# A change to a kernel

A Trainium2 kernel in Tile for eight cores. Each change is traced through the code before it is run; then its result is given, and at the end why.

## The reference

~~~python
import numpy as np
import jax
import jax.numpy as jnp
def _softmax(x, axis=-1):
    return jax.nn.softmax(x, axis=axis)
def _gelu(x):
    return jax.nn.gelu(x, approximate=True)
def _silu(x):
    return jax.nn.silu(x)
def _sigmoid(x):
    return jax.nn.sigmoid(x)
def _layernorm(x, axis=-1, eps=1e-05):
    m = jnp.mean(x, axis=axis, keepdims=True)
    v = jnp.var(x, axis=axis, keepdims=True)
    return (x - m) / jnp.sqrt(v + eps)
def _scatter_add(tgt, idx, src, axis=0):
    return tgt.at[idx].add(src)
def _segment_sum(src, seg, n):
    return jax.ops.segment_sum(src, seg, n)
kernel_name = 'mk_rec_standalone_d1_rec_r8_a2f685'
def setup_float32(seed: int=0):
    np.random.seed(seed)
    _w = jnp.asarray
    def _rec_inputs():
        import jax
        import jax.numpy as jnp
        _rk = jax.random.key(0)
        r_entity_idxs = jax.random.bernoulli(jax.random.fold_in(_rk, 1), 0.5, (1024, 12500)).astype(jnp.float32)
        return r_entity_idxs
    r_entity_idxs = _rec_inputs()
    def _L0_rec_setup():
        import jax, jax.numpy as jnp
        import numpy as np
        BATCH = 256
        N_ENTITIES = 12500
        LATENT = 128
        key = jax.random.key(0)
        k1, k2 = jax.random.split(key)
        entity_idxs = jax.random.randint(k1, (BATCH, N_ENTITIES), 0, 2).astype(jnp.float32)
        W = jax.random.normal(k2, (LATENT, N_ENTITIES), dtype=jnp.float32) * (1.0 / np.sqrt(N_ENTITIES))
        return {'entity_idxs': entity_idxs, 'W': W}
    _L0_rec_all = _L0_rec_setup()
    _L0_rec_in = {k: v for k, v in _L0_rec_all.items() if k in ('W',)}
    del _L0_rec_all
    return {'r_entity_idxs': r_entity_idxs, 'L0_rec_W': _L0_rec_in['W']}
def reference_float32(r_entity_idxs, L0_rec_W):
    import jax
    import jax.numpy as jnp
    def _L0_rec_ref(entity_idxs, W):
        import jax, jax.numpy as jnp
        import numpy as np
        BATCH = 256
        N_ENTITIES = 12500
        LATENT = 128
        entities = jnp.einsum('be,le->bl', entity_idxs, W)
        s = jnp.sum(entity_idxs, axis=1)
        s_safe = jnp.where(s != 0, s, 1.0)
        scale = jnp.where(s != 0, 1.0 / s_safe, 1.0)
        return entities * scale[:, None]
    y = _L0_rec_ref(r_entity_idxs, L0_rec_W)
    return y
_drawn_inputs = setup_float32
def setup_float32(seed=0):
    import zlib
    import numpy as np
    out = dict(_drawn_inputs(seed))
    spreads = {}
    factors = {}
    for name, (base, spread) in spreads.items():
        noise = np.random.default_rng([zlib.crc32(name.encode()), seed]).standard_normal(out[name].shape)
        drawn = base * np.exp(spread * noise) if base else spread * noise
        out[name] = jnp.asarray(drawn.astype(out[name].dtype))
    for name, factor in factors.items():
        out[name] = (out[name] * factor).astype(out[name].dtype)
    return out
def setup_inputs():
    return {k: jnp.asarray(v).astype(jnp.bfloat16) for k, v in setup_float32(0).items()}
def reference(**inputs):
    out = reference_float32(**{k: v.astype(jnp.float32) for k, v in inputs.items()})
    return jax.tree.map(lambda v: v.astype(jnp.bfloat16), out)
~~~

## The kernel

This version passes the check below.

~~~python
import concourse.bass as bass
from concourse import mybir
from concourse.libnrt import ArmIdentity
from concourse.masks import make_identity
from concourse.replica_groups import get_dma_mask_from_physical
BF = mybir.dt.bfloat16
F32 = mybir.dt.float32
U32 = mybir.dt.uint32
ALU = mybir.AluOpType
P = 128
E = 12500
CE = 1536
G = CE // 4
NB = 8
CB = G // 64
REM0 = 8 * CE
REM = E - REM0
LOADS = [(0, 4), (4, 8), (12, 4), (16, 4), (20, 4), (24, 4), (28, 4)]
POOL = {3: (2, 3), 4: (3,)}
NQ = 4
R1 = 5
R2 = NB - R1
HL = 64
TURN = (1, 0, 2, 3)
LEFT = {0: 7, 6: 5, 7: 6, **{k + 1: k for k in range(R1)}}
GROUPS = [list(range(8))]
PE_, ACT_, POOL_, SP_, DVE_ = (
    mybir.EngineType.PE,
    mybir.EngineType.Activation,
    mybir.EngineType.Pool,
    mybir.EngineType.SP,
    mybir.EngineType.DVE,
)
def input_shard_spec():
    return {}
def kernel(tc, ins, outs):
    nc = tc.nc
    x, w, out = ins["r_entity_idxs"], ins["L0_rec_W"], outs[0]
    phys_of = {a.logical: a.pa for a in (ArmIdentity(k, n=128) for k in range(128))}
    def mask(src, dst):
        return get_dma_mask_from_physical(phys_of[src].phys, phys_of[dst].phys)
    def units(dst, ranks):
        return sum(mask(dst - dst % 8 + q, dst).bit_count() for q in ranks)
    with (
        tc.tile_pool(name="sb", bufs=1) as sb,
        tc.tile_pool(name="ps", bufs=1, space=bass.MemoryType.PSUM) as ps,
        tc.manual_schedule(engines={PE_, ACT_, DVE_, POOL_, SP_}),
    ):
        ident = sb.tile([P, P], BF, name="ident")
        wst = sb.tile([P, 4, G], BF, name="wst")
        wtr = sb.tile([P, CB, P], U32, name="wtr")
        wt1 = sb.tile([P, CB, 2, 129], BF, name="wt1")
        xst = [
            sb.tile([P, n, G], BF, name=f"xst{h0}") for h0, n in LOADS
        ]
        def staged(k):
            for t, (h0, n) in zip(xst, LOADS):
                if h0 <= 4 * k < h0 + n:
                    return t[:].rearrange("p (h u) e -> p u h e", h=4)[:, k - h0 // 4]
        xtr = [sb.tile([P, CB, P], U32, name=f"xtr{k}") for k in range(NB)]
        xl = sb.tile([P, 256], BF, name="xl")
        wl = sb.tile([P, 256], BF, name="wl")
        xlt = sb.tile([P, 2, P], BF, name="xlt")
        wlt = sb.tile([P, 2, 129], BF, name="wlt")
        part = [sb.tile([P, 130], BF, name=f"part{k}") for k in range(R1)]
        recv1 = sb.tile([P, 9, 130], BF, name="recv1")
        recv2 = sb.tile([P, R2 - 1, 9, 130], BF, name="recv2")
        r7 = sb.tile([P, 2, 9, HL], BF, name="r7")
        got7 = sb.tile([P, 130], BF, name="got7")
        s7 = sb.tile([P, 9], F32, name="s7")
        ygat = sb.tile([P, NQ, P], BF, name="ygat")
        y1 = sb.tile([P, P], BF, name="y1")
        y2 = sb.tile([P, NB - NQ, P], BF, name="y2")
        gate = sb.tile([P, 2], BF, name="gate")
        small = sb.tile([P, 4, 2, 4], F32, name="small")
        part += [recv2[:, k, 7, :] for k in range(R2 - 1)]
        nc.vector.memset(wt1[:, :, :, 128:129], 1.0)
        nc.vector.memset(wlt[:, :, 128:129], 1.0)
        def rows(k, cols):
            if k < NQ:
                v = x[: NQ * P, cols].rearrange("(i h t) e -> t i h e", h=4, t=NQ)
                return v[TURN[k]]
            first = k - k % 2
            v = x[first * P : (first + 2) * P, cols]
            return v.rearrange("(h i t) e -> t i h e", h=4, t=2)[k % 2]
        def load_piece(eng, r, k, j, h):
            eng.dma_start(
                out=xst[j][:, 4 * k + h - LOADS[j][0], :],
                in_=rows(k, slice(r * CE, (r + 1) * CE))[:, h, :].rearrange(
                    "i (g e) -> g i e", g=4
                ),
            )
        def load(eng, r, dst, src, groups=range(4)):
            for g in groups:
                c = r * CE + g * G
                eng.dma_start(
                    out=dst[32 * g : 32 * g + 32, :, :],
                    in_=src(slice(c, c + G)),
                )
        def load_block(eng, r, j, groups=range(4)):
            load(eng, r, xst[j][:], lambda c: rows(LOADS[j][0] // 4, c), groups)
        def load_left(eng, k):
            v = rows(k, slice(E - 256, E))
            eng.dma_start(out=xl[:], in_=v.rearrange("i h e -> h i e"))
        def pair(cols):
            return x[: NQ * P, cols].rearrange("(i s u) e -> u i s e", s=8, u=2)[0]
        for arm in tc.SwitchCoreId([SP_, POOL_], n=128):
            r = arm.logical % 8
            for h in range(LOADS[0][1]):
                load_piece(nc.gpsimd, r, 0, 0, h)
            load_left(nc.gpsimd, LEFT[r])
            nc.gpsimd.dma_start(out=wl[:], in_=w[:, E - 256 : E])
            load(nc.sync, r, wst[:], lambda c: w[:, c].rearrange("(h i) e -> i h e", i=32))
            for j in range(1, len(LOADS) - 2):
                h0, n = LOADS[j]
                if n == 8:
                    load(nc.sync, r, xst[j][:], pair)
                else:
                    load_block(nc.sync, r, j, [g for g in range(4) if g not in POOL.get(j, ())])
            for h in range(4):
                load_piece(nc.sync, r, NB - 2, len(LOADS) - 2, h)
            for h in (1, 3):
                load_piece(nc.sync, r, NB - 1, len(LOADS) - 1, h)
        make_identity(nc, ident[:])
        def turn(dst, src, c0, c1):
            nc.vector.transpose(
                out=dst[:, c0:c1, :].rearrange("p c (h i) -> p h c i", i=32),
                in_=src[:, :, 64 * c0 : 64 * c1].bitcast(U32),
            )
        for c in range(0, CB, 2):
            turn(wtr[:], wst[:], c, c + 2)
            nc.scalar.copy(
                out=wt1[:, c : c + 2, :, 0:128].rearrange("p c t l -> p c l t"),
                in_=wtr[:, c : c + 2, :].bitcast(BF).rearrange("p c (l t) -> p c l t", t=2),
            )
        def keep_busy(acc, n):
            for _ in range(n):
                nc.tensor.matmul(
                    acc[:],
                    lhsT=wtr[:, CB - 1, 0:64].bitcast(BF),
                    rhs=wtr[:, CB - 2 : CB, :].bitcast(BF).rearrange("p c e -> p (c e)"),
                    start=True,
                    stop=True,
                )
        def evac(dst, acc):
            nc.scalar.copy(out=dst[:, 0:128], in_=acc[:, 0:128])
            nc.scalar.copy(out=dst.bitcast(F32)[:, 64:65], in_=acc[:, 128:129])
        def turns(k, sizes=(4,), cuts=((0, CB),)):
            t, h = staged(k), 0
            for q, n in enumerate(sizes):
                for c0, c1 in cuts if q == len(sizes) - 1 else [(0, CB)]:
                    turn(xtr[k][:, :, 32 * h : 32 * (h + n)], t[:, h : h + n, :], c0, c1)
                h += n
        def product(k, acc, l0=0, l1=129):
            xb = xtr[k][:].bitcast(BF).rearrange("p c (b t) -> p c t b", t=2)
            for c in range(CB):
                for t in range(2):
                    nc.tensor.matmul(
                        acc[:, 0 : l1 - l0],
                        lhsT=xb[:, c, t, :],
                        rhs=wt1[:, c, t, l0:l1],
                        start=(c == 0 and t == 0),
                        stop=(c == CB - 1 and t == 1),
                    )
        sizes = [128, REM - 128]
        accr = ps.tile([P, 512], F32, name="accr")
        tp = accr[:, 256:512].bitcast(BF).rearrange("p (q j e) -> p q j e", q=2, j=2)
        def left_turn():
            o = 256 - REM
            for q, sz in enumerate(sizes):
                for j, t in enumerate((xl, wl)):
                    nc.tensor.transpose(
                        tp[0:sz, q, j, :], t[:, o + q * P : o + q * P + sz], ident[:]
                    )
        def left_copy():
            for q, sz in enumerate(sizes):
                nc.scalar.copy(out=xlt[0:sz, q, :], in_=tp[0:sz, q, 0, :])
                nc.scalar.copy(out=wlt[0:sz, q, 0:128], in_=tp[0:sz, q, 1, :])
        def left():
            for q, sz in enumerate(sizes):
                nc.tensor.matmul(
                    accr[:, 0:129],
                    lhsT=xlt[0:sz, q, :],
                    rhs=wlt[0:sz, q, :],
                    start=q == 0,
                    stop=q == 1,
                )
            nc.scalar.copy(out=recv1[:, 8, :].bitcast(F32)[:, 64:65], in_=accr[:, 128:129])
            nc.scalar.copy(out=s7[:, 8:9], in_=accr[:, 128:129])
            evac(got7[:], accr)
            for b in range(2):
                nc.scalar.copy(out=r7[:, b, 8, :], in_=accr[:, HL * b : HL * b + HL])
        def fold(acc, srcs, n=P):
            for j, s in enumerate(srcs):
                nc.tensor.matmul(
                    acc[:, 0:n],
                    lhsT=ident[:],
                    rhs=s,
                    start=False,
                    stop=j == len(srcs) - 1,
                    skip_group_check=True,
                )
        def sums(got):
            return got.bitcast(F32)[..., 64]
        def divisor(sm, parts):
            nc.vector.reduce_sum(out=sm[:, :, 0], in_=parts, axis=mybir.AxisListType.X)
            nc.vector.scalar_tensor_tensor(
                out=sm[:, :, 1],
                in0=sm[:, :, 0],
                scalar=0.0,
                in1=sm[:, :, 0],
                op0=ALU.is_equal,
                op1=ALU.add,
            )
            nc.vector.reciprocal(out=sm[:, :, 2], in_=sm[:, :, 1])
        with tc.collective(
            replica_groups=GROUPS, shared_outs=[recv1[:], recv2[:], r7[:], s7[:], ygat[:], y2[:, 0, :]], sems=8
        ) as cc:
            s1, s3, own, s6, s7all, s7near, *s7far = cc.sems
            sent = [0] * 128
            def push(me, to, dst, src, sem):
                pa = phys_of[to]
                m = mask(me, to)
                sent[me] += m.bit_count()
                cc.remote_dma(
                    dst,
                    src,
                    remote_sem=sem,
                    local_sem=own,
                    dma_engine_mask=m,
                    pid=pa.pnc,
                    routing_id=pa.rid,
                )
            acc = [
                ps.tile([P, 512], F32, name=f"acc{k}", tag="acc", bufs=2)
                if k < R1
                else ps.tile([P, 512], F32, name=f"acc{k}")
                for k in range(NB)
            ]
            acc7 = [ps.tile([P, 512], F32, name="acc7b"), acc[NB - 1]]
            def row_block(k):
                if k:
                    turns(k)
                else:
                    turns(k, (1, 1, 1, 1), ((0, CB // 2), (CB // 2, CB)))
                product(k, acc[k])
                evac(part[k][:] if k < R1 else part[k], acc[k])
            def to_reducer(me, k):
                if me % 8 == k + 1:
                    nc.gpsimd.tensor_copy(recv1[:, k + 1, :], part[k][:])
                else:
                    push(me, me - me % 8 + k + 1, recv1[:, me % 8, :], part[k][:], s1)
            def peers(r):
                return [q for q in range(8) if q != r]
            keep_busy(acc[NB - 1], 4)
            row_block(0)
            row_block(1)
            for arm in tc.SwitchCoreId([POOL_], n=128):
                for j, groups in POOL.items():
                    load_block(nc.gpsimd, arm.logical % 8, j, groups)
                nc.gpsimd.tensor_copy(gate[:], part[1][:, 0:2])
                for h in (0, 2):
                    load_piece(nc.gpsimd, arm.logical % 8, NB - 1, len(LOADS) - 1, h)
            row_block(2)
            left_turn()
            row_block(3)
            left_copy()
            row_block(4)
            left()
            row_block(5)
            turns(6, (2, 2))
            product(6, acc[6])
            evac(part[6], acc[6])
            turns(7, (2, 2), ((0, 2), (2, 4), (4, CB)))
            product(7, acc7[1], HL, 129)
            product(7, acc7[0], 0, HL)
            nc.scalar.copy(out=s7[:, 7:8], in_=acc7[1][:, HL : HL + 1])
            for b in (1, 0):
                nc.scalar.copy(out=r7[:, b, 7, :], in_=acc7[b][:, 0:HL])
            def store(eng, k0, n, src):
                dst = out[k0 * P : (k0 + n) * P, :]
                eng.dma_start(
                    out=dst.rearrange("(i h t) l -> h i (t l)", h=4, t=n)
                    if k0 < NQ
                    else dst.rearrange("(p t) l -> p t l", t=n),
                    in_=src,
                )
            for arm in tc.SwitchCoreId([PE_, ACT_, DVE_, POOL_, SP_], n=128):
                me, r = arm.logical, arm.logical % 8
                base = me - r
                for k in (4, 0, 1, 2, 3, 5, 6):
                    if k < R1:
                        to_reducer(me, k)
                    elif r:
                        sem = s6 if k == 6 else s1
                        if LEFT[r] == k:
                            push(me, base, recv2[:, k - R1, 8, :], got7[:], sem)
                        push(me, base, recv2[:, k - R1, r - 1, :], part[k], sem)
                if r:
                    push(me, base, s7[:, r - 1 : r], s7[:, 7:8], s7all)
                    for b in (1, 0):
                        push(
                            me,
                            base,
                            r7[:, b, r - 1, :],
                            r7[:, b, 7, :],
                            s7far[b] if r > 3 else s7near,
                        )
                if 1 <= r <= R1:
                    cc.wait_inc(s1, units(me, peers(r)), acquire=[recv1[:, 0:8, :]])
                    sm = small[:, 0, 0:1, :]
                    divisor(sm, sums(recv1[:].rearrange("p (n r) e -> p n r e", n=1)))
                    fold(accr, [recv1[:, j, 0:128] for j in range(8)])
                    nc.scalar.mul(y1[:], accr[:, 0:128], sm[:, 0, 2:3])
                    push(
                        me, base, ygat[:, TURN[r - 1], :] if r <= NQ else y2[:, 0, :], y1[:], s3
                    )
                if not r:
                    got = [recv2[:, 0, 0:7, :], recv2[:, 0, 8, :]]
                    cc.wait_inc(s1, units(me, peers(0) + [6]), acquire=got)
                    fold(acc[5], [recv2[:, 0, j, 0:128] for j in (8, *range(7))])
                    sm = small[:, 0, 0:1, :]
                    divisor(sm, sums(recv2[:, 0:1]))
                    nc.scalar.mul(y2[:, 1, :], acc[5][:, 0:128], sm[:, 0, 2:3])
                    got = [recv2[:, 1, 0:7, :], recv2[:, 1, 8, :]]
                    cc.wait_inc(s6, units(me, peers(0) + [7]), acquire=got)
                    fold(acc[6], [recv2[:, 1, j, 0:128] for j in (8, *range(7))])
                    sm = small[:, 1, 0:1, :]
                    divisor(sm, sums(recv2[:, 1:2]))
                    nc.scalar.mul(y2[:, 2, :], acc[6][:, 0:128], sm[:, 0, 2:3])
                    cc.wait_inc(s7all, units(me, peers(0)), acquire=[s7[:, 0:7]])
                    sm = small[:, 2, 0:1, :]
                    divisor(sm, s7[:].rearrange("p (n r) -> p n r", n=1))
                    cc.wait_inc(s7near, 2 * units(me, [1, 2, 3]), acquire=[r7[:, :, 0:3, :]])
                    for b in (1, 0):
                        fold(acc7[b], [r7[:, b, j, :] for j in (8, 0, 1, 2)], HL)
                    for b in (1, 0):
                        cc.wait_inc(s7far[b], units(me, [4, 5, 6, 7]), acquire=[r7[:, b, 3:7, :]])
                        fold(acc7[b], [r7[:, b, j, :] for j in range(3, 7)], HL)
                    nc.scalar.mul(y2[:, 3, HL:P], acc7[1][:, 0:HL], sm[:, 0, 2:3])
                    nc.vector.tensor_scalar_mul(y2[:, 3, 0:HL], acc7[0][:, 0:HL], sm[:, 0, 2:3])
                    cc.wait_inc(s3, units(me, range(1, R1 + 1)), acquire=[ygat[:], y2[:, 0, :]])
                    store(nc.sync, 0, NQ, ygat[:])
                    store(nc.gpsimd, NQ, 2, y2[:, 0:2, :])
                    store(nc.sync, NQ + 2, 2, y2[:, 2:4, :])
                cc.wait_inc(own, sent[me], block_collective=True)
~~~

## The check

Each version is built for the chip and then run in the instruction-level simulator with its race detector on. The run must end, and the outputs must be finite and agree with the reference within bounds. A version can fail by a data race, a semaphore race, a deadlock, NaN or inf, wrong values, a read of memory that it has not written, or a refusal by the build. The simulator fills memory that was never written with NaN and refuses most reads of bytes that still belong to an earlier tile. Tile gives a tile its slot at its first write; tiles of one tag take their slots in the order in which the code first writes them, while other ready work may be reordered; a deadlock over slots is found when the kernel is built.

## Change 1, to the kernel above

~~~diff
--- before.py
+++ after.py
@@ -16,12 +16,11 @@
 REM0 = 8 * CE
 REM = E - REM0
 LOADS = [(0, 4), (4, 8), (12, 4), (16, 4), (20, 4), (24, 4), (28, 4)]
-POOL = {3: (2, 3), 4: (3,)}
-NQ = 4
+POOL = {3: (2, 3), 4: (2, 3)}
+QUADS = ((1, 0, 2, 5), (3, 4, 6, 7))
 R1 = 5
 R2 = NB - R1
 HL = 64
-TURN = (1, 0, 2, 3)
 LEFT = {0: 7, 6: 5, 7: 6, **{k + 1: k for k in range(R1)}}
 GROUPS = [list(range(8))]
 PE_, ACT_, POOL_, SP_, DVE_ = (
@@ -68,21 +67,19 @@
         r7 = sb.tile([P, 2, 9, HL], BF, name="r7")
         got7 = sb.tile([P, 130], BF, name="got7")
         s7 = sb.tile([P, 9], F32, name="s7")
-        ygat = sb.tile([P, NQ, P], BF, name="ygat")
+        y = [sb.tile([P, 4, P], BF, name=f"yq{q}") for q in range(2)]
         y1 = sb.tile([P, P], BF, name="y1")
-        y2 = sb.tile([P, NB - NQ, P], BF, name="y2")
         gate = sb.tile([P, 2], BF, name="gate")
         small = sb.tile([P, 4, 2, 4], F32, name="small")
         part += [recv2[:, k, 7, :] for k in range(R2 - 1)]
         nc.vector.memset(wt1[:, :, :, 128:129], 1.0)
         nc.vector.memset(wlt[:, :, 128:129], 1.0)
+        def place(k):
+            return next((q, b.index(k)) for q, b in enumerate(QUADS) if k in b)
         def rows(k, cols):
-            if k < NQ:
-                v = x[: NQ * P, cols].rearrange("(i h t) e -> t i h e", h=4, t=NQ)
-                return v[TURN[k]]
-            first = k - k % 2
-            v = x[first * P : (first + 2) * P, cols]
-            return v.rearrange("(h i t) e -> t i h e", h=4, t=2)[k % 2]
+            q, t = place(k)
+            v = x[4 * q * P : 4 * (q + 1) * P, cols]
+            return v.rearrange("(i h t) e -> t i h e", h=4, t=4)[t]
         def load_piece(eng, r, k, j, h):
             eng.dma_start(
                 out=xst[j][:, 4 * k + h - LOADS[j][0], :],
@@ -100,10 +97,11 @@
         def load_block(eng, r, j, groups=range(4)):
             load(eng, r, xst[j][:], lambda c: rows(LOADS[j][0] // 4, c), groups)
         def load_left(eng, k):
-            v = rows(k, slice(E - 256, E))
-            eng.dma_start(out=xl[:], in_=v.rearrange("i h e -> h i e"))
+            q, t = place(k)
+            v = x[4 * q * P : 4 * (q + 1) * P, E - 256 : E]
+            eng.dma_start(out=xl[:], in_=v.rearrange("(p t) e -> t p e", t=4)[t])
         def pair(cols):
-            return x[: NQ * P, cols].rearrange("(i s u) e -> u i s e", s=8, u=2)[0]
+            return x[: 4 * P, cols].rearrange("(i s u) e -> u i s e", s=8, u=2)[0]
         for arm in tc.SwitchCoreId([SP_, POOL_], n=128):
             r = arm.logical % 8
             for h in range(LOADS[0][1]):
@@ -124,11 +122,11 @@
         make_identity(nc, ident[:])
         def turn(dst, src, c0, c1):
             nc.vector.transpose(
-                out=dst[:, c0:c1, :].rearrange("p c (h i) -> p h c i", i=32),
+                out=dst[:, :, c0:c1, :],
                 in_=src[:, :, 64 * c0 : 64 * c1].bitcast(U32),
             )
         for c in range(0, CB, 2):
-            turn(wtr[:], wst[:], c, c + 2)
+            turn(wtr[:].rearrange("p c (h i) -> p h c i", h=4), wst[:], c, c + 2)
             nc.scalar.copy(
                 out=wt1[:, c : c + 2, :, 0:128].rearrange("p c t l -> p c l t"),
                 in_=wtr[:, c : c + 2, :].bitcast(BF).rearrange("p c (l t) -> p c l t", t=2),
@@ -146,10 +144,10 @@
             nc.scalar.copy(out=dst[:, 0:128], in_=acc[:, 0:128])
             nc.scalar.copy(out=dst.bitcast(F32)[:, 64:65], in_=acc[:, 128:129])
         def turns(k, sizes=(4,), cuts=((0, CB),)):
-            t, h = staged(k), 0
+            t, h, dst = staged(k), 0, xtr[k][:].rearrange("p c (i h) -> p h c i", h=4)
             for q, n in enumerate(sizes):
                 for c0, c1 in cuts if q == len(sizes) - 1 else [(0, CB)]:
-                    turn(xtr[k][:, :, 32 * h : 32 * (h + n)], t[:, h : h + n, :], c0, c1)
+                    turn(dst[:, h : h + n], t[:, h : h + n, :], c0, c1)
                 h += n
         def product(k, acc, l0=0, l1=129):
             xb = xtr[k][:].bitcast(BF).rearrange("p c (b t) -> p c t b", t=2)
@@ -214,9 +212,9 @@
             )
             nc.vector.reciprocal(out=sm[:, :, 2], in_=sm[:, :, 1])
         with tc.collective(
-            replica_groups=GROUPS, shared_outs=[recv1[:], recv2[:], r7[:], s7[:], ygat[:], y2[:, 0, :]], sems=8
+            replica_groups=GROUPS, shared_outs=[recv1[:], recv2[:], r7[:], s7[:], y[0][:], y[1][:]], sems=8
         ) as cc:
-            s1, s3, own, s6, s7all, s7near, *s7far = cc.sems
+            s1, s3a, s3b, own, s6, s7near, *s7far = cc.sems
             sent = [0] * 128
             def push(me, to, dst, src, sem):
                 pa = phys_of[to]
@@ -277,13 +275,13 @@
             nc.scalar.copy(out=s7[:, 7:8], in_=acc7[1][:, HL : HL + 1])
             for b in (1, 0):
                 nc.scalar.copy(out=r7[:, b, 7, :], in_=acc7[b][:, 0:HL])
-            def store(eng, k0, n, src):
-                dst = out[k0 * P : (k0 + n) * P, :]
-                eng.dma_start(
-                    out=dst.rearrange("(i h t) l -> h i (t l)", h=4, t=n)
-                    if k0 < NQ
-                    else dst.rearrange("(p t) l -> p t l", t=n),
-                    in_=src,
+            def y_of(k):
+                q, t = place(k)
+                return y[q][:, t, :]
+            def store(q):
+                nc.sync.dma_start(
+                    out=out[4 * q * P : 4 * (q + 1) * P, :].rearrange("(p t) l -> p t l", t=4),
+                    in_=y[q][:],
                 )
             for arm in tc.SwitchCoreId([PE_, ACT_, DVE_, POOL_, SP_], n=128):
                 me, r = arm.logical, arm.logical % 8
@@ -297,50 +295,49 @@
                             push(me, base, recv2[:, k - R1, 8, :], got7[:], sem)
                         push(me, base, recv2[:, k - R1, r - 1, :], part[k], sem)
                 if r:
-                    push(me, base, s7[:, r - 1 : r], s7[:, 7:8], s7all)
+                    sem7 = s7far if r > 3 else [s7near, s7near]
+                    push(me, base, s7[:, r - 1 : r], s7[:, 7:8], sem7[1])
                     for b in (1, 0):
-                        push(
-                            me,
-                            base,
-                            r7[:, b, r - 1, :],
-                            r7[:, b, 7, :],
-                            s7far[b] if r > 3 else s7near,
-                        )
+                        push(me, base, r7[:, b, r - 1, :], r7[:, b, 7, :], sem7[b])
                 if 1 <= r <= R1:
                     cc.wait_inc(s1, units(me, peers(r)), acquire=[recv1[:, 0:8, :]])
                     sm = small[:, 0, 0:1, :]
                     divisor(sm, sums(recv1[:].rearrange("p (n r) e -> p n r e", n=1)))
                     fold(accr, [recv1[:, j, 0:128] for j in range(8)])
                     nc.scalar.mul(y1[:], accr[:, 0:128], sm[:, 0, 2:3])
-                    push(
-                        me, base, ygat[:, TURN[r - 1], :] if r <= NQ else y2[:, 0, :], y1[:], s3
-                    )
+                    push(me, base, y_of(r - 1), y1[:], s3b if r > 3 else s3a)
                 if not r:
                     got = [recv2[:, 0, 0:7, :], recv2[:, 0, 8, :]]
                     cc.wait_inc(s1, units(me, peers(0) + [6]), acquire=got)
                     fold(acc[5], [recv2[:, 0, j, 0:128] for j in (8, *range(7))])
                     sm = small[:, 0, 0:1, :]
                     divisor(sm, sums(recv2[:, 0:1]))
-                    nc.scalar.mul(y2[:, 1, :], acc[5][:, 0:128], sm[:, 0, 2:3])
+                    nc.scalar.mul(y_of(5), acc[5][:, 0:128], sm[:, 0, 2:3])
+                    cc.wait_inc(
+                        s7near,
+                        3 * units(me, [1, 2, 3]),
+                        acquire=[r7[:, :, 0:3, :], s7[:, 0:3]],
+                    )
+                    for b in (1, 0):
+                        fold(acc7[b], [r7[:, b, j, :] for j in (8, 0, 1, 2)], HL)
                     got = [recv2[:, 1, 0:7, :], recv2[:, 1, 8, :]]
                     cc.wait_inc(s6, units(me, peers(0) + [7]), acquire=got)
                     fold(acc[6], [recv2[:, 1, j, 0:128] for j in (8, *range(7))])
                     sm = small[:, 1, 0:1, :]
                     divisor(sm, sums(recv2[:, 1:2]))
-                    nc.scalar.mul(y2[:, 2, :], acc[6][:, 0:128], sm[:, 0, 2:3])
-                    cc.wait_inc(s7all, units(me, peers(0)), acquire=[s7[:, 0:7]])
+                    nc.scalar.mul(y_of(6), acc[6][:, 0:128], sm[:, 0, 2:3])
                     sm = small[:, 2, 0:1, :]
-                    divisor(sm, s7[:].rearrange("p (n r) -> p n r", n=1))
-                    cc.wait_inc(s7near, 2 * units(me, [1, 2, 3]), acquire=[r7[:, :, 0:3, :]])
                     for b in (1, 0):
-                        fold(acc7[b], [r7[:, b, j, :] for j in (8, 0, 1, 2)], HL)
-                    for b in (1, 0):
-                        cc.wait_inc(s7far[b], units(me, [4, 5, 6, 7]), acquire=[r7[:, b, 3:7, :]])
+                        far = [r7[:, b, 3:7, :]] + ([s7[:, 3:7]] if b else [])
+                        cc.wait_inc(s7far[b], (b + 1) * units(me, [4, 5, 6, 7]), acquire=far)
+                        if b:
+                            divisor(sm, s7[:].rearrange("p (n r) -> p n r", n=1))
                         fold(acc7[b], [r7[:, b, j, :] for j in range(3, 7)], HL)
-                    nc.scalar.mul(y2[:, 3, HL:P], acc7[1][:, 0:HL], sm[:, 0, 2:3])
-                    nc.vector.tensor_scalar_mul(y2[:, 3, 0:HL], acc7[0][:, 0:HL], sm[:, 0, 2:3])
-                    cc.wait_inc(s3, units(me, range(1, R1 + 1)), acquire=[ygat[:], y2[:, 0, :]])
-                    store(nc.sync, 0, NQ, ygat[:])
-                    store(nc.gpsimd, NQ, 2, y2[:, 0:2, :])
-                    store(nc.sync, NQ + 2, 2, y2[:, 2:4, :])
+                    nc.scalar.mul(y_of(7)[:, HL:P], acc7[1][:, 0:HL], sm[:, 0, 2:3])
+                    nc.vector.tensor_scalar_mul(y_of(7)[:, 0:HL], acc7[0][:, 0:HL], sm[:, 0, 2:3])
+                    near = [y_of(k) for k in range(3)]
+                    cc.wait_inc(s3a, units(me, [1, 2, 3]), acquire=near)
+                    store(0)
+                    cc.wait_inc(s3b, units(me, range(4, R1 + 1)), acquire=[y[1][:, 0:2, :]])
+                    store(1)
                 cc.wait_inc(own, sent[me], block_collective=True)
~~~

### Trace

1. The diff, hunk by hunk.
   - Constants: `POOL[4]` becomes `(2, 3)`; `NQ` and `TURN` go; `QUADS` arrives.
   - Tiles: `ygat` and `y2` become `y[0]`, `y[1]`, each [P, 4, P] BF.
   - `place`, `rows`, `load_left`, `pair`: DRAM row mapping of x.
   - `turn`, the `wtr` call, `turns`: `turn` now takes a view already in (p, h, c, i) order. `xtr` columns become (i h) in place of (h i).
   - Collective: `shared_outs` lists `y[0]`, `y[1]`; `s3` splits into `s3a`, `s3b`; `s7all` goes.
   - `store`: one form, two calls, both on sync.
   - Tail: `s7` pushes ride `sem7[1]`; the near fold moves ahead of the `s6` wait; y goes through `y_of`.

2. Names. Are `NQ`, `TURN`, `ygat`, `y2`, `s3` or `s7all` still used anywhere? `NQ` stood in `rows`, `pair`, `store`, the tiles and the push; all are rewritten. `TURN` stood in `rows` and the push, `s7all` in one push and one wait; all are replaced. Unpacking eight sems gives s1, s3a, s3b, own, s6, s7near, which is six, so `*s7far` holds two. Closed.

3. `place`: 1→(0,0), 0→(0,1), 2→(0,2), 5→(0,3), 3→(1,0), 4→(1,1), 6→(1,2), 7→(1,3). Every block appears once, so the 1024 rows are partitioned as 512q + 4m + t.

4. Paired load of blocks 1 and 2. `pair` takes rows 16i + 2s, s = 0..7. `staged` reads slot s = 2h + u, with u = 0 for k=1 and u = 1 for k=2. The row is 16i + 4h + 2u, so t is 0 for block 1 and 2 for block 2. `place` gives 0 and 2. They agree.

5. Other blocks. `rows(k)` yields [32, 4, cols] at row 512q + 16i + 4h + t. `load` writes it into a [32, n=4, 384] destination. For k=5 that is q=0, t=3; for k=7, q=1, t=3. `load_piece` indexes `[:, h, :]`, leaving [32, 1536], rearranged to [4, 32, 384] as before. Shapes hold.

6. Do product rows and leftover rows agree? `xtr[k][:].rearrange("p c (i h) -> p h c i", h=4)` puts (h, i) at column b = 4i + h. The x row 512q + 16i + 4h + t is therefore 512q + 4b + t. `load_left` uses `"(p t) e -> t p e"` at `[t]`, so partition p holds row 512q + 4p + t. The fold through `ident` and `accr` adds partition b to partition b, so the orders match. The store views out as `(p t) l`, giving row 4p + t at `y[q][p, t]`. All three agree, including q.

7. Is the new transpose output legal? It is [128, n, c, 32] with element steps (1, 128, 4) after the partition step; before, it was (32, 128, 1). The rank is unchanged, dim 0 still steps one partition row, and the dtype is U32 on both sides in SBUF. The input is unchanged. The Trainium skill's VectorE page describes 32×32 blocks in SBUF and names no unit-step output; its SBUF page treats later dims as element steps along the partition. A 16-byte step costs cachelines, not values. Bounds: the largest c=5, i=31, h=3 gives 5·128 + 127, the last element. k=0 runs n=1 for h = 0, 1, 2, then cuts (0,3) and (3,6) for h=3; k=7 runs n=2, then three cuts over h=2..3. Every column is written. That the builder accepts step 4 here is the one point no printed line settles; nothing printed refuses it.

8. Weights: the `wtr` view `"p c (h i) -> p h c i"` is now made before slicing c instead of after. Columns are still 32h + i, matching `wst`'s `(h i)`. Same bytes.

9. `POOL[4] = (2, 3)`: sync loads groups 0, 1 of j=4, Pool loads 2, 3, covering partitions 0–63 and 64–127. The Pool load is traced before `row_block(4)` reads `xst16`. Closed.

10. Semaphore counts at rank 0, with u(q) = units from q. A near rank (1–3) sends s7, r7[1], r7[0] on `s7near`: 3u each; the wait is `3 * units(me, [1, 2, 3])`. A far rank (4–7) sends s7 and r7[1] on `s7far[1]`: 2u; r7[0] on `s7far[0]`: u; the waits are `(b + 1) * units(...)`, 2 and 1. Each wait is the full total for its semaphore, so no partial mix of increments can meet it. Pushes still add to `own` and `sent` together, and their number is unchanged.

11. `s7` reads: `divisor(sm, s7...)` reads columns 0–8. Columns 0–2 are acquired by the near wait, 3–6 by the `b=1` far wait, and 7 and 8 are copied locally by ACT. The loop runs b=1 first, and `divisor` follows that wait. Closed.

12. y semaphores: ranks 1, 2, 3 use `s3a` for blocks 0, 1, 2, slots y[0] 1, 0, 2; ranks 4, 5 use `s3b` for blocks 3, 4, slots y[1] 0, 1. The waits are on `[1, 2, 3]` and `range(4, 6)`, with acquires over exactly those slots. Slot y[0] 3 is `y_of(5)`; y[1] 2 and 3 are `y_of(6)` and the two halves of `y_of(7)`. Both stores read only written bytes.

13. Is a local write into a shared tile harmful? `y_of(5)` lies in bytes 768–1023 of each y[0] row; remote writes fill bytes 0–767. The ranges are disjoint. `recv2[:, k, 7, :]` shows that form already: written locally, shared, and left out of the acquire. Local engine writes reach the store's DMA through Tile's own dependencies, and the remote slots through the acquires.

14. Order and deadlock. Rank 0 now waits s1, s7near, s6, s7far, s3a, s3b. Peers push blocks 5, 6, s7 and r7 before their own `s1` wait, so none of these hangs on rank 0's tail. A reducer's `s1` needs rank 0's `to_reducer` pushes, which precede rank 0's first wait. No cycle.

15. PSUM. The near fold writes acc7b and acc[7]; `fold(acc[6])` uses another bank, and ACT then reads acc[6] or acc[5] in banks of their own. Between product(7) and the folds no start=True write reaches the acc7 banks, so the written-bits persist and the folds add. HL=64 columns stay inside those written. Slot 7 of r7 is rightly left out, being already in the accumulator; slot 8 carries the leftover. Closed.

16. Weighing: layout, counts, acquires and order all close. The riskiest new access is the stepped transpose output into `xtr`; its values are closed by the matching b = 4i + h in `load_left` and `store`, and its legality is only lightly supported. The forecast is a pass, with a build refusal as the main residual.

Verdict before the run: it passes the check (chance of passing: 85 in 100).

### Result

The version passed the check.

## Why change 1 passed

A near version deadlocked:

~~~text
concourse.bass_interp.DeadlockException: Deadlock detected!
Tile y1_137 (needed by I-4855, InstActivation from kernel.py::307) is waiting for a slot of tag 'y1' (without tag= or offset=, a tile's tag is its name) of pool 'sb' (bufs=1); all of that tag's slots are held by y1_136.
If the tiles on a line above must be live at the same time, raise bufs= for their tag or give some of them another tag.
Core 0, ins I-4856, InstRemoteDMAHostgenTriggerAnt from kernel.py::223 deadlocked waiting for instruction I-4855, InstActivation from kernel.py::307 to complete in instruction I-4856
[cut]
~~~

From that version to this one:

~~~diff
--- before.py
+++ after.py
@@ -68,5 +68,5 @@
         got7 = sb.tile([P, 130], BF, name="got7")
         s7 = sb.tile([P, 9], F32, name="s7")
-        y = [sb.tile([P, 4, P], BF, name=f"y{q}") for q in range(2)]
+        y = [sb.tile([P, 4, P], BF, name=f"yq{q}") for q in range(2)]
         y1 = sb.tile([P, P], BF, name="y1")
         gate = sb.tile([P, 2], BF, name="gate")
~~~

The place where this could most easily have broken is the naming of the new output tiles. Change 1 replaces `ygat` and `y2` with a list of two tiles and keeps `y1 = sb.tile([P, P], BF, name="y1")` beside it. The message states the rule: without `tag=` or `offset=`, a tile's tag is its name, and pool `sb` has `bufs=1`.

In the near version `name=f"y{q}"` gives `y0` and `y1`. The second list tile and the reducer's `y1` then share one tag and one slot. The message shows it: `y1_137`, needed by an activation, waits for the slot held by `y1_136`. Counted from the hunk headers of change 1, line 307 is `nc.scalar.mul(y1[:], accr[:, 0:128], sm[:, 0, 2:3])`, and line 223 is the `cc.remote_dma` of `push`, the send that waits on it. The holder is `y[1]`, a shared output of the collective, which must stay live until `store(1)`; the reducer's `y1` must be written while it is live.

Here `name=f"yq{q}"` gives `yq0` and `yq1`, names no other tile has, so each gets its own slot. The remaining risks close too: row order is 4b + t in `turns`, `load_left` and `store`, and each of `s3a`, `s3b`, `s7near`, `s7far` is waited for at its full total.

The trace in hindsight. The row-order step (6) and the semaphore counts (10–12) carried the pass, and they recount correctly. The trace never tested tags. Step 2 checked that removed names were gone, yet not whether the new tile names collide with `y1`, which is where the near version failed.

Step 14 is false in "Rank 0 now waits s1, s7near, s6, s7far, s3a, s3b" as a sequence: without `block_collective=True`, `cc.wait_inc` itself holds no engine, and later accesses to the acquired buffers wait. Its finding of no cycle stands.

Step 9 is false in "before `row_block(4)` reads `xst16`": `LOADS[4]` is `(20, 4)`, so `POOL[4]` loads `xst20`, which `row_block(5)` reads. The Pool load is traced before that block too, so the step's conclusion stands.

Step 7 left the stepped transpose output to a guess about the builder; the result settles that the build and simulator accept it. On a chip it is not run.

To carry over. When a change adds tiles whose names come from an f-string, expand the names and compare them with every other tile of the same pool: without `tag=` or `offset=`, equal names share a tag, and under `bufs=1` two that must be live together deadlock the build.
